# A change to a kernel

A Trainium2 kernel in raw Bass. Each change is traced through the code before it is run; then its result is given, and at the end why.

## The inputs

From the reference program:

~~~python
kernel_name = 'mk_adaln_d1_jaxref_r8_ad3f20'
_drawn_inputs = setup_inputs
def setup_inputs(seed: int=0):
    np.random.seed(seed)
    _w = jnp.asarray
    def _L0_attn_setup():
        import jax, jax.numpy as jnp
        import numpy as np
        NUM_HEADS = 16
        LN_EPS = 1e-05
        key = jax.random.key(seed)
        ks = jax.random.split(key, 5)
        B, S, E = (4, 128, 128)
        x = jax.random.normal(ks[0], (B, S, E), dtype=jnp.float32)
        Wq = jax.random.normal(ks[1], (E, E), dtype=jnp.float32) * E ** (-0.5)
        Wk = jax.random.normal(ks[2], (E, E), dtype=jnp.float32) * E ** (-0.5)
        Wv = jax.random.normal(ks[3], (E, E), dtype=jnp.float32) * E ** (-0.5)
        Wo = jax.random.normal(ks[4], (E, E), dtype=jnp.float32) * E ** (-0.5)
        gamma = jnp.ones((E,), dtype=jnp.float32)
        beta = jnp.zeros((E,), dtype=jnp.float32)
        return {'x': x, 'Wq': Wq, 'Wk': Wk, 'Wv': Wv, 'Wo': Wo, 'gamma': gamma, 'beta': beta}
    _L0_attn_in = _L0_attn_setup()
    def _L0_ffn_setup():
        import jax, jax.numpy as jnp
        import numpy as np
        E, K = (8, 2)
        key = jax.random.key(seed)
        ks = jax.random.split(key, 5)
        B, S, H, I = (2, 128, 128, 512)
        scale_h = 1.0 / np.sqrt(H)
        scale_i = 1.0 / np.sqrt(I)
        return {'hidden_states': jax.random.normal(ks[0], (B, S, H), jnp.float32), 'conf_w': jax.random.normal(ks[1], (E, H), jnp.float32) * 0.1 * scale_h, 'conf_b': jnp.zeros((E,), jnp.float32), 'gate_w': jax.random.normal(ks[2], (E, I, H), jnp.float32) * scale_h, 'up_w': jax.random.normal(ks[3], (E, I, H), jnp.float32) * scale_h, 'down_w': jax.random.normal(ks[4], (E, H, I), jnp.float32) * scale_i, 'wealth': jnp.ones((E,), jnp.float32)}
    _L0_ffn_in = _L0_ffn_setup()
    _L0_c = _w((lambda *s: np.random.randn(*s).astype(np.float32) * 0.05)(8, 128))
    _L0_wmod = _w((lambda *s: np.random.randn(*s).astype(np.float32) * 0.05)(128, 6 * 128) * 128 ** (-0.5))
    _d = {'L0_attn_x': _L0_attn_in['x'], 'L0_attn_Wq': _L0_attn_in['Wq'], 'L0_attn_Wk': _L0_attn_in['Wk'], 'L0_attn_Wv': _L0_attn_in['Wv'], 'L0_attn_Wo': _L0_attn_in['Wo'], 'L0_attn_gamma': _L0_attn_in['gamma'], 'L0_attn_beta': _L0_attn_in['beta'], 'L0_ffn_conf_w': _L0_ffn_in['conf_w'], 'L0_ffn_conf_b': _L0_ffn_in['conf_b'], 'L0_ffn_gate_w': _L0_ffn_in['gate_w'], 'L0_ffn_up_w': _L0_ffn_in['up_w'], 'L0_ffn_down_w': _L0_ffn_in['down_w'], 'L0_ffn_wealth': _L0_ffn_in['wealth'], 'L0_c': _L0_c, 'L0_wmod': _L0_wmod}
    _x0 = _d['L0_attn_x']
    _d['L0_attn_x'] = jax.random.normal(jax.random.fold_in(jax.random.key(seed), 1), (8, 512, 128), dtype=_x0.dtype)
    del _x0
    return _d
def setup_inputs(seed=0):
    import zlib
    import numpy as np
    out = dict(_drawn_inputs(seed))
    spreads = {'L0_attn_gamma': (1.0, 0.2),
     'L0_attn_beta': (0.0, 0.33),
     'L0_ffn_conf_b': (0.0, 0.1),
     'L0_ffn_wealth': (1.0, 0.2)}
    factors = {}
    for name, (base, spread) in spreads.items():
        noise = np.random.default_rng([zlib.crc32(name.encode()), seed]).standard_normal(out[name].shape)
        drawn = base * np.exp(spread * noise) if base else spread * noise
        out[name] = jnp.asarray(drawn.astype(out[name].dtype))
    for name, factor in factors.items():
        out[name] = (out[name] * factor).astype(out[name].dtype)
    return out
~~~

## The kernel

This version passes the check below. Parts that the changes do not touch are left out, as marked.

~~~python
from contextlib import ExitStack
import concourse.bass as bass
from concourse import mybir
ALU = mybir.AluOpType
ACT = mybir.ActivationFunctionType
AX = mybir.AxisListType
F32 = mybir.dt.float32
BF16 = mybir.dt.bfloat16
I32 = mybir.dt.int32
P = 128
B = 8
S = 512
E = 128
H = 16
D = E // H
TB = S // P
G = 4
J = H // G
NT = B * TB
# ... lines 20 to 24 left out
STEPS = B * G
# ... lines 26 to 29 left out
UNITS = 10
NBANKS, TBANKS = 4, 2
CHUNKS = (0, 1, 3, 2)
NX = 8
FF = 512
FC = FF // P
REGION = B * S + P
ROW = 132
TOK = B * S
FTILES = (2 * TOK) // P + NX - 1
PAIR = 2 * TB
YROWS = 2 * TOK + 2 * NX * P + TB
XROWS = NX * REGION + NX * P
U = 6
# ... lines 44 to 49 stand in the diff
        return [(0, k, 3, 512)]
    if k < 8:
# ... lines 52 to 65 left out
def adaln_attention_moe(nc, x, cT, wmod, wqT, wkT, wvT, woT, gamma, beta,
# ... lines 67 to 69 left out
    xd = nc.dram_tensor("dispatched", [XROWS, ROW], F32, kind="Internal").ap()
    yd = nc.dram_tensor("expert_out", [YROWS, E], F32, kind="Internal").ap()
    with ExitStack() as ctx:
        def sb(name, shape, dt=F32):
            return ctx.enter_context(nc.sbuf_tensor(name, shape, dt))
        sems = {}
        def sem(name):
            sems[name] = ctx.enter_context(nc.semaphore(name))
            return sems[name]
        psN = ctx.enter_context(nc.psum_tensor("psN", [P, NBANKS, 512], F32))
        psT = ctx.enter_context(nc.psum_tensor("psT", [P, TBANKS, 512], F32))
        psO = ctx.enter_context(nc.psum_tensor("psO", [P, 512], F32))
        psM = ctx.enter_context(nc.psum_tensor("psM", [P, 512], F32))
        xall = sb("xall", [P, B, TB, E])
# ... lines 84 to 88 left out
        vaug = sb("vaug", [P, TB, H, 32])
# ... lines 90 to 97 left out
        on = sb("on", [P, TB, E])
        onn = sb("onn", [P, TB, E])
        lnT = sb("lnT", [P, S])
        proj = sb("proj", [P, TB, E])
# ... lines 102 to 110 left out
        stO = sb("stO", [P, TB, 6])
        mvO = sb("mvO", [P, TB, 2])
# ... lines 113 to 125 left out
        modbc = sb("modbc", [P, B, 4, E])
# ... lines 127 to 138 left out
        ones = sb("ones", [P, P])
        before_t = sb("before_t", [P, P])
        padtok = sb("padtok", [P, 2 * NX], I32)
# ... lines 142 to 145 left out
        rows = sb("rows", [P, TB, ROW])
        xn2 = sb("xn2", [P, TB, E])
        h2T = sb("h2T", [P, S])
        st2 = sb("st2", [P, TB, 6])
        mv2 = sb("mv2", [P, TB, 2])
        vare2 = sb("vare2", [P, TB])
        rstd2 = sb("rstd2", [P, TB])
        en = sb("en", [P, TB, NX])
        bids, masked_b, t2, t3, first, second, both = (
            sb(n, [P, TB, NX]) for n in ("bids", "masked_b", "t2", "t3", "first", "second", "both"))
        taken = sb("taken", [P, TB + 1, NX])
# ... lines 157 to 161 left out
        base = sb("base", [P, NX])
# ... lines 163 to 165 left out
        thr = sb("thr", [P, NT])
        jv_i = sb("jv_i", [P, FTILES], I32)
        jv = sb("jv", [P, FTILES])
        part_i = sb("part_i", [P, 1], I32)
        part = sb("part", [P, 1])
        ntile = sb("ntile", [P, NX])
# ... lines 172 to 177 stand in the diff
        dsc = [sb(f"dsc{i}", [P, 4]) for i in range(U)]
        dest = [sb(f"dest{i}", [P, 1], I32) for i in range(U)]
        ew_in, fc_in = sem("ew_in"), sem("fc_in")
        f_zero, f_const, f_chain = sem("f_zero"), sem("f_const"), sem("f_chain")
        sr_chain, rsr_chain, rsr_ready, xr_ready = sem("sr_chain"), sem("rsr_chain"), sem("rsr_ready"), sem("xr_ready")
        h2_chain, h2_ready, h2T_full, h2T_ready = sem("h2_chain"), sem("h2_ready"), sem("h2T_full"), sem("h2T_ready")
        z_full, z_ready = sem("z_full"), sem("z_ready")
# ... lines 185 to 190 stand in the diff
        xgT_full, xgT_ready, ew_ready, g_full, u_full, sg_ready, hh_ready = (
            sem("xgT_full"), sem("xgT_ready"), sem("ew_ready"), sem("g_full"), sem("u_full"), sem("sg_ready"),
            sem("hh_ready"))
        y_full, dsc_chain, y_ready = sem("y_full"), sem("dsc_chain"), sem("y_ready")
        y_out = [sem(f"y_out{i}") for i in range(U)]
        yp_in = [sem(f"yp_in{i}") for i in range(B)]
        second_ready, c2_chain, fin_ready = sem("second_ready"), sem("c2_chain"), sem("fin_ready")
        fin_out = sem("fin_out")
        c_in, wm_in, w_in = sem("c_in"), sem("wm_in"), sem("w_in")
        x_in = [sem(f"x_in{b}") for b in range(B)]
        zeroed, ident_ready, consts_ready, vaug_set = sem("zeroed"), sem("ident_ready"), sem("consts_ready"), sem("vaug_set")
        c_exp, c_silu, c_chain = sem("c_exp"), sem("c_silu"), sem("c_chain")
        modT_full, modT_ready, mod8_full, mod8_chain, mod8_ready = (
            sem("modT_full"), sem("modT_ready"), sem("mod8_full"), sem("mod8_chain"), sem("mod8_ready"))
# ... lines 205 to 215 left out
        m_in = [sem(f"m_in{g}") for g in range(G)]
        t_full, exp_done, masked = sem("t_full"), sem("exp_done"), sem("masked")
        pv_done, oT_ready, og_full, og_rec, og_done = (
            sem("pv_done"), sem("oT_ready"), sem("og_full"), sem("og_rec"), sem("og_done"))
        so_chain, rso_chain, rso_ready, onn_ready = sem("so_chain"), sem("rso_chain"), sem("rso_ready"), sem("onn_ready")
        lnT_full, lnT_ready, wo_full, proj_ready, x1_ready = (
            sem("lnT_full"), sem("lnT_ready"), sem("wo_full"), sem("proj_ready"), sem("x1_ready"))
        out_done = sem("out_done")
        banks = [psN[:, i] for i in range(NBANKS)] + [psT[:, i] for i in range(TBANKS)]
        psG, psU, psX = banks[0:2], banks[2:4], banks[5][:, 0:P]
        psY = psO[:, 0:E]
        psF = banks[0:4]
        abs8, clamp8, sign8 = (probs[0:B, 1, i * 4 * E:(i + 1) * 4 * E].rearrange("p (i e) -> p i e", i=4)
# ... lines 229 to 235 stand in the diff
        space_q = [qst_all[:].rearrange("p g j s -> p (g j s)").bitcast(F32), 0]
        def carve(space, *shape):
# ... lines 238 to 245 left out
            return v.rearrange("p (" + " ".join(names) + ") -> p " + " ".join(names),
                               **dict(zip(names, shape)))
# ... lines 248 to 262 stand in the diff
              for b in range(B)]
        def slots_of(b):
            return slots_last if isinstance(b, int) and b == B - 1 else slots
        passed = {e: sem(f"passed_{e}") for e in ("sp", "pe", "dve", "pool")}
        def hold(name, eng, s, value):
            eng.wait_ge(s, value)
            if not isinstance(value, int):
                eng.sem_inc(passed[name], 1)
        def step_at(b, g, n):
            return b + (g + n) // G, (g + n) % G
        def has_earlier(b):
            return not (isinstance(b, int) and b == 0)
# ... lines 275 to 292 left out
        def _(sp):
# ... lines 294 to 325 left out
            def step(b, g):
# ... lines 327 to 336 left out
                if isinstance(b, int) and 1 <= G * b + g <= 6:
                    for i in (2 * (G * b + g - 1), 2 * (G * b + g - 1) + 1):
                        dst, src = ((gu_w[:, :, 0], gateT), (gu_w[:, :, 1], upT), (down_w, downT))[i // 4]
                        e = slice(i % 4 * (NX // 4), (i % 4 + 1) * (NX // 4))
                        sp.dma_start(dst[:, e], src[:, e]).then_inc(ew_in, 16)
# ... lines 342 to 344 left out
            for g in range(G):
                sp.wait_ge(consts_ready, g + 1)
# ... lines 347 to 349 left out
            def tile_in(i, u):
                j = U * i + u
                if not (isinstance(i, int) and i == 0):
                    hold("sp", sp, xgT_full, j - U + 1)
# ... lines 354 to 372 stand in the diff
                tile_in(TURNS - 1, u)
            pairs_in(sp, 0)
            for b in range(B):
                sp.wait_ge(fin_ready, b + 1)
                sp.dma_start(out[b].rearrange("(n p) e -> p n e", p=P), xall[:, b]).then_inc(fin_out, 16)
            sp.wait_ge(fin_out, 16 * B)
        @block.tensor
        def _(pe):
            bank = [None]
            def take(free=None):
                if bank[0] is not None:
                    pe.wait_ge(*bank[0])
                bank[0] = free
# ... lines 386 to 407 left out
            def values(b, g, c):
# ... lines 409 to 415 left out
                base, stride, _ = probs_block(blk)
# ... lines 417 to 422 left out
            def turn_values(b, g):
                take((og_done, 4 * b + g + 1))
                pe.wait_ge(oT_ready, 4 * b + g + 1)
                for n in range(TB):
                    mm = pe.transpose(psM[:, n * P:(n + 1) * P], oT[:, n * P:(n + 1) * P], identf[:])
                mm.then_inc(og_full, 1)
# ... lines 429 to 450 left out
            def turn_attn(b):
                take((lnT_ready, b + 1))
                pe.wait_ge(onn_ready, b + 1)
                for n in range(TB):
                    mm = pe.transpose(psM[:, n * P:(n + 1) * P], onn[:, n, :], identf[:])
                mm.then_inc(lnT_full, 1)
            def project_o(b):
                take((proj_ready, b + 1))
                for n in range(TB):
                    mm = pe.matmul(psM[:, n * P:(n + 1) * P], lnT[:, n * P:(n + 1) * P], wo[:], start=True, stop=True)
                mm.then_inc(wo_full, 1)
# ... lines 462 to 464 left out
            def turn_h(b):
                if h_bank(b) is psM:
                    take((h2T_ready, b + 1))
                pe.wait_ge(h2_ready, b + 1)
                for n in range(TB):
                    mm = pe.transpose(h_bank(b)[:, n * P:(n + 1) * P], rows_of(b)[:, n, 0:E], identf[:])
                mm.then_inc(h2T_full, 1)
            def experts(b):
# ... lines 473 to 482 left out
            def rank(b):
                if h_bank(b) is psM:
                    take((r_chain, LINKS * b + 21))
                else:
                    pe.wait_ge(z_ready, b + 1)
                pe.wait_ge(taken_chain, 5 * b + 6)
# ... lines 489 to 494 stand in the diff
                        nat(*step_at(b, g, 2), k)
                    if k < UNITS:
                        scores(b, g, k)
                    if k == 1 and g == 2 and has_batch(b - 2):
                        rank(b - 2)
# ... lines 500 to 525 left out
                        if g == 1 and k == 6:
                            project_v(b + 1)
# ... lines 528 to 533 stand in the diff
            for i in range(2):
                mm = pe.matmul(psM[:, i * B:(i + 1) * B], wm[:, i * E:(i + 1) * E], csil[:], start=True, stop=True)
            mm.then_inc(modT_full, 1)
            take((mod8_chain, 1))
            pe.matmul(psM[0:B, :], csil[:], wm[:, 2 * E:6 * E], start=True, stop=True).then_inc(mod8_full, 1)
# ... lines 539 to 560 left out
            all_steps(step)
            L = B - 1
# ... lines 563 to 579 stand in the diff
                if not (isinstance(i, int) and j == 0):
                    pe.wait_ge(xgT_ready, j)
                pe.transpose(psX, xg[u][:, 0:E], identf[:]).then_inc(xgT_full, 1)
            def gate_up(i, u):
                j, par = U * i + u, u % 2
# ... lines 585 to 593 left out
            def down(i, u):
# ... lines 595 to 597 left out
                if not (isinstance(i, int) and j == 0):
                    pe.wait_ge(y_ready, j)
                for c in range(FC):
                    mm = pe.matmul(psY, hh[par][:, c * P:(c + 1) * P], down_w[:, bass.ds(e, 1), c, :],
                                   start=(c == 0), stop=(c == FC - 1))
# ... lines 603 to 619 stand in the diff
        @block.scalar
        def _(act):
            act.wait_ge(c_in, 16)
            nc.scalar.activation(cse[:], cs[:], ACT.Exp, scale=-1.0).then_inc(c_exp, 1)
            def h_norm(b, tiles=range(TB)):
                if 0 in tiles:
                    act.wait_ge(rsr_ready, b + 1)
                    if has_earlier(b):
                        act.wait_ge(h2_ready, b)
# ... lines 629 to 643 left out
            def o_norm(b, tiles=range(TB)):
# ... lines 645 to 692 left out
            def keep_attn(b):
                act.wait_ge(lnT_full, b + 1)
                nc.scalar.activation(lnT[:], psM[:], ACT.Identity, scale=gam[:, 0:1], bias=bet[:, 0:1]
                                     ).then_inc(lnT_ready, 1)
# ... lines 697 to 699 left out
            def keep_h(b):
                act.wait_ge(h2T_full, b + 1)
                if has_earlier(b):
                    act.wait_ge(z_full, b)
                nc.scalar.activation(h2T[:], h_bank(b)[:], ACT.Copy).then_inc(h2T_ready, 1)
            def keep_z(b):
                act.wait_ge(z_full, b + 1)
                if has_earlier(b):
                    act.wait_ge(r_chain, LINKS * (b - 1) + 1 if isinstance(b, int) else LINKS * b)
                nc.scalar.activation(en[:].rearrange("p n e -> p (n e)"), h_bank(b)[:, 0:TB * NX], ACT.Exp, scale=-1.0
                                     ).then_inc(z_ready, 1)
            def exp_bids(b):
                act.wait_ge(r_chain, LINKS * b + 16)
                nc.scalar.activation(edbid[:], dbid[:], ACT.Exp).then_inc(ed_ready, 1)
# ... lines 714 to 757 left out
            for b in range(EARLY):
                keep_spread(b, psT[:, b % TBANKS])
            keep_max(0, 0)
            shift_in(1)
            high(1, q_full, qparts, q_hi)
# ... lines 763 to 776 stand in the diff
                if not (isinstance(i, int) and j < 2):
                    act.wait_ge(u_full, j - 1)
                nc.scalar.activation(ew[par][:].rearrange("p k f -> p (k f)"),
                                     gu_w[:, bass.ds(e, 1)].rearrange("p o k f -> p (o k f)"), ACT.Copy).then_inc(ew_ready, 1)
            def silu(i, u):
                j, par = U * i + u, u % 2
                act.wait_ge(g_full, j + 1)
                if not (isinstance(i, int) and j < 2):
                    act.wait_ge(hh_ready, j - 1)
                nc.scalar.activation(sg[par], psG[par], ACT.Silu).then_inc(sg_ready, 1)
            def at(i, u):
                return i + u // U, u % U
            def turn(i, last=False):
                for u in range(LAST if last else U):
                    if not (last and u == LAST - 1):
                        keep_weights(*at(i, u + 1))
                    silu(i, u)
# ... lines 794 to 802 stand in the diff
            for b in range(B):
                act.wait_ge(yp_in[b], 16)
# ... lines 805 to 809 left out
        def _(dve):
# ... lines 811 to 819 left out
            def stats(src, s6, chain, tiles):
                for n in tiles:
                    V.bn_stats(s6[:, n, :], src[:, n, :]).then_inc(chain, 1)
            def mean_var(s6, m2, chain, b, used):
                if used is not None and has_earlier(b):
                    hold("dve", dve, used, b)
                hold("dve", dve, chain, 8 * b + 4)
                for n in range(TB):
                    V.bn_aggr(m2[:, n, :], s6[:, n, :]).then_inc(chain, 1)
            def norm(src, m2, rs, dst, done, tiles):
                for n in tiles:
                    last = V.tensor_scalar(dst[:, n, :], src[:, n, :], m2(n), rs(n), ALU.subtract, ALU.mult)
                if TB - 1 in tiles:
                    last.then_inc(done, 1)
# ... lines 834 to 870 left out
            def normalise(b, g):
# ... lines 872 to 880 left out
            def gate_out(b):
                dve.wait_ge(wo_full, b + 1)
                if not (isinstance(b, int) and b == 0):
                    dve.wait_ge(x1_ready, b)
                nc.vector.tensor_tensor(proj[:], psM[:].rearrange("p (n e) -> p n e", n=TB),
                                        modbc[:, b, 0:1, :].broadcast_to([P, TB, E]), ALU.mult).then_inc(proj_ready, 1)
            def h_stats(b, tiles):
                hold("dve", dve, x1_ready, b + 1)
                stats(xall[:, b], st2, sr_chain, tiles)
            def over(ap, shape):
                return ap.unsqueeze(2).broadcast_to(shape)
            grid = [P, TB, NX]
            def route(b, i):
# ... lines 894 to 963 left out
            def step(b, g):
                for k in range(NAT):
# ... lines 966 to 1012 left out
                    if has_batch(b - 1):
                        if g == 1:
                            if k == 2:
                                hold("dve", dve, og_done, 4 * b)
                                stats(on, stO, so_chain, (0, 1))
                            if k == 3:
                                stats(on, stO, so_chain, (2, 3))
                            if k == 4:
# ... lines 1021 to 1031 stand in the diff
            nc.vector.tensor_copy(modT[:, 0, :], psM[:, 0:B]).then_inc(modT_ready, 1)
            dve.wait_ge(mod8_full, 1)
            nc.vector.tensor_copy(mod8[:].rearrange("p i e -> p (i e)"), psM[0:B, :]).then_inc(mod8_chain, 1)
# ... lines 1035 to 1051 left out
            for i in (0, 3):
                nc.vector.scalar_tensor_tensor(out=mod8[:, i, :], in0=sign8[:, i, :], scalar=-1.0, in1=clamp8[:, i, :],
                                               op0=ALU.add, op1=ALU.mult).then_inc(mod8_chain, 1)
            nc.vector.tensor_scalar_add(mod8[:, 2, :], mod8[:, 2, :], 1.0).then_inc(mod8_chain, 1)
            dve.wait_ge(mod8_chain, 10)
            nc.vector.nop().then_inc(mod8_ready, 1)
# ... lines 1058 to 1060 left out
            for dst, src in ((pri, pri_i), (base, base_i), (thr, thr_i), (jv, jv_i), (part, part_i), (tok, tok_i)):
                link(V.tensor_copy(dst[:], src[:]))
# ... lines 1063 to 1068 stand in the diff
            for k in range(NAT):
                maxima(0, 0, k)
# ... lines 1071 to 1078 left out
            residue(1, q_hi, qparts, qres, q_r1, q_parts)
            middle(1, qres, qparts, q_r1, q_mid)
# ... lines 1081 to 1136 stand in the diff
                if not (isinstance(i, int) and j < 2):
                    dve.wait_ge(u_full, j - 1)
                V.tensor_copy(xgT[par], psX).then_inc(xgT_ready, 1)
            def multiply(i, u):
                j, par = U * i + u, u % 2
                dve.wait_ge(sg_ready, j + 1)
                dve.wait_ge(u_full, j + 1)
                if not (isinstance(i, int) and j < 2):
                    dve.wait_ge(y_full, j - 1)
                V.tensor_tensor(hh[par], sg[par], psU[par], ALU.mult).then_inc(hh_ready, 1)
            def weights(i, u):
# ... lines 1148 to 1154 left out
                V.scalar_tensor_tensor(out=d[:, 0:1], in0=m[:, C_E0:C_E0 + 1], scalar=e, in1=m[:, C_W0:C_W0 + 1],
                                       op0=ALU.is_equal, op1=ALU.mult).then_inc(dsc_chain, 1)
                V.scalar_tensor_tensor(out=d[:, 1:2], in0=m[:, C_E0:C_E0 + 1], scalar=e, in1=m[:, C_W1:C_W1 + 1],
                                       op0=ALU.not_equal, op1=ALU.mult).then_inc(dsc_chain, 1)
                V.tensor_scalar(d[:, 2:3], m[:, C_E0:C_E0 + 1], e, float(TB), ALU.not_equal, ALU.mult).then_inc(dsc_chain, 1)
                dve.wait_ge(dsc_chain, 5 * j + 3)
                V.tensor_tensor(d[:, 3:4], d[:, 0:1], d[:, 1:2], ALU.add).then_inc(dsc_chain, 1)
                V.tensor_tensor(dest[u][:], d[:, 2:3], m[:, C_TOK:C_TOK + 1], ALU.add).then_inc(dsc_chain, 1)
            def weigh(i, u):
                j = U * i + u
                dve.wait_ge(y_full, j + 1)
                dve.wait_ge(dsc_chain, 5 * j + 5)
# ... lines 1167 to 1183 stand in the diff
            for b in range(B):
                dve.wait_ge(second_ready, b + 1)
                total = psF[b % len(psF)].rearrange("p (n e) -> p n e", n=TB)
                V.tensor_tensor(total, total, yp[b][:, 0], ALU.add).then_inc(c2_chain, 1)
# ... lines 1188 to 1191 left out
        def _(pool):
# ... lines 1193 to 1226 left out
            def o_inv(b):
                inv_shift(mvO, vareO, rstdO, shiftO, so_chain, onn_ready, rso_chain, rso_ready, b)
            def h_inv(b):
                inv_shift(mv2, vare2, rstd2, shift2, sr_chain, xr_ready, rsr_chain, rsr_ready, b)
            def low(b, res, parts, mid, done):
                hold("pool", pool, mid, b + 1)
                gp.tensor_tensor(parts[:, 2, :], res[:], parts[:, 1, :], ALU.subtract).then_inc(done, 1)
            def mask(b, g, c):
                base, stride, units = probs_block(CHUNKS[c])
# ... lines 1236 to 1239 left out
            def add_attn(b):
                hold("pool", pool, proj_ready, b + 1)
                gp.tensor_tensor(xall[:, b], xall[:, b], proj[:], ALU.add).then_inc(x1_ready, 1)
            def h_scale(b):
                hold("pool", pool, xr_ready, b + 1)
# ... lines 1245 to 1257 stand in the diff
                    hold("pool", pool, taken_chain, 5 * b + 2 + n)
                    gp.tensor_tensor(taken[:, n + 1], taken[:, n], both[:, n], ALU.add).then_inc(taken_chain, 1)
            def scatter(b, tiles):
                hold("pool", pool, r_chain, LINKS * (b + 1))
                for n in tiles:
                    for k in range(2):
                        gp.indirect_dma_start(xd[:, :], bass.IndirectOffsetOnAxis(ap=slots_of(b)[:, k, n:n + 1], axis=0),
                                              rows_of(b)[:, n, :], None).then_inc(dispatched, 16)
# ... lines 1266 to 1311 left out
            gp.iota(padtok[:], pattern=[[P, 2 * NX]], base=2 * TOK, channel_multiplier=1).then_inc(f_const, 1)
            low(0, qres, qparts, q_mid, q_parts)
            low(0, kres, kparts, k_mid, k_parts)
# ... lines 1315 to 1335 stand in the diff
                send(TURNS - 1, u)
            for b in range(B):
                pool.wait_ge(c2_chain, 2 * b + 2)
                gp.tensor_tensor(xall[:, b], xall[:, b], yp[b][:, 0], ALU.add).then_inc(fin_ready, 1)
# ... lines 1340 to 1372 left out
~~~

## The check

Each version is built for the chip and then run in the instruction-level simulator with its race detector on. The run must end, and the outputs must be finite and agree with the reference within bounds. A version can fail by a data race, a semaphore race, a deadlock, NaN or inf, wrong values, a read of memory that it has not written, or a refusal by the build. The simulator fills memory that was never written with NaN and refuses most reads of bytes that still belong to an earlier tile.

## Change 1, to the kernel above

~~~diff
--- before.py
+++ after.py
@@ -44,6 +44,11 @@
 TURNS = -(-FTILES // U)
 LAST = FTILES - U * (TURNS - 1)
 LINKS = 27
+HEAD = 5
+FULL_B = 5
+N1 = U * HEAD
+N2 = FTILES - N1
+assert N1 * P <= 2 * S * FULL_B - NX * (P - 1)
 C_TOK, C_E0, C_W0, C_W1 = 128, 129, 130, 131
 def nat_blocks(k):
     if k < 4:
@@ -172,6 +177,12 @@
         cums = [sb(f"cums{i}", [P, 4 + NX]) for i in range(2)]
         counts = sb("counts", [P, NX])
         padslots = sb("padslots", [P, NX], I32)
+        full_base = sb("full_base", [P, NX])
+        nfull = sb("nfull", [P, NX])
+        nhead = sb("nhead", [P, NX + 1])
+        passed_by = sb("passed_by", [P, N2 * NX])
+        tile_used = sb("tile_used", [P, N2])
+        tile_row = sb("tile_row", [P, N2])
         tile_e = sb("tile_e", [P, FTILES])
         tile_row_i = sb("tile_row_i", [P, FTILES], I32)
         tile_w_i = sb("tile_w_i", [P, FTILES], I32)
@@ -185,6 +196,7 @@
         taken_chain = sem("taken_chain")
         r_chain, ed_ready, slot_full, count_full = (
             sem("r_chain"), sem("ed_ready"), sem("slot_full"), sem("count_full"))
+        head_counted = sem("head_counted")
         dispatch_ready, tiles_ready, dispatched, pads_out = (
             sem("dispatch_ready"), sem("tiles_ready"), sem("dispatched"), sem("pads_out"))
         xg_in = [sem(f"xg_in{i}") for i in range(U)]
@@ -229,7 +241,6 @@
                                for i in range(3))
         wm = probs[:, 0, 0:6 * E]
         rowsel = down_w[0:B, NX - 2:NX].rearrange("p e c f -> p (e c f)").rearrange("p (b t) -> p b t", b=B)
-        space_v = [vaug[:].rearrange("p n h c -> p (n h c)"), 0]
         space_p = [probs[:, 1, :], 0]
         space_w = [probs[:, 0, :], 0]
         space_k = [kst_all[:].rearrange("p g j s -> p (g j s)").bitcast(F32), 0]
@@ -248,15 +259,13 @@
         sg, hh = ([carve(space_p, FF) for _ in range(2)] for _ in range(2))
         ew = [carve(space_w, 2, FF) for _ in range(2)]
         xgT = [carve(space_p, P) for _ in range(2)]
-        passed_by, passed_n = (carve(space_p, FTILES, NX) for _ in range(2))
-        over_thr = carve(space_v, NX, NT)
-        tile_used, tile_row = (carve(space_v, FTILES) for _ in range(2))
+        over_thr = passed_by[:, 0:NX * NT].rearrange("p (e i) -> p e i", e=NX)
         xg = [carve(space_k, ROW) for _ in range(U)]
         ysb = [carve(space_k, E) for _ in range(U)]
         padrows = carve(space_q, 2 * NX, ROW)
         rows_last = carve(space_k, TB, ROW)
         def h_bank(b):
-            return psN[:, 0] if isinstance(b, int) and b == B - 2 else psM
+            return psT[:, 0] if isinstance(b, int) and b == B - 2 else psM
         def rows_of(b):
             return rows_last if isinstance(b, int) and b == B - 1 else rows
         yp = [probs[:, b // 4, b % 4 * 2 * TB * E:(b % 4 + 1) * 2 * TB * E].rearrange("p (k n e) -> p k n e", k=2, n=TB)
@@ -354,19 +363,26 @@
                     hold("sp", sp, dsc_chain, 5 * (j - U + 1))
                 row = sp.value_load(tile_row_i[0:1, bass.ds(j, 1)], min_val=0, max_val=XROWS - P)
                 sp.dma_start(xg[u], xd[bass.ds(row, P), :]).then_inc(xg_in[u], 16)
-            sp.wait_ge(dispatch_ready, 1)
-            sp.dma_start(xd[NX * REGION:XROWS, :].rearrange("(n p) c -> p n c", p=P), padrows[:, NX:, :]
-                         ).then_inc(pads_out, 16)
-            sp.wait_ge(dispatch_ready, 2)
-            for e in range(NX):
+            def pads_out_of(e):
+                if e == 0:
+                    sp.wait_ge(dispatch_ready, 1)
+                    sp.dma_start(xd[NX * REGION:XROWS, :].rearrange("(n p) c -> p n c", p=P), padrows[:, NX:, :]
+                                 ).then_inc(pads_out, 16)
+                    sp.wait_ge(dispatch_ready, 2)
                 row = sp.value_load(padslots[0:1, e:e + 1], min_val=0, max_val=XROWS - P)
                 sp.dma_start(xd[bass.ds(row, P), :], padrows[:, e, :]).then_inc(pads_out, 16)
+            sp.wait_ge(dispatched, 16 * 2 * TB * FULL_B)
+            sp.wait_ge(t_full, UNITS * (STEPS - 2))
+            sp.wait_ge(tiles_ready, 1)
+            for j in range(N1):
+                tile_in(*divmod(j, U))
+                if N1 - 7 <= j < N1 - 3:
+                    pads_out_of(2 * (j - N1 + 7))
+                    pads_out_of(2 * (j - N1 + 7) + 1)
             sp.wait_ge(pads_out, 16 * (1 + NX))
-            sp.wait_ge(tiles_ready, 1)
+            sp.wait_ge(tiles_ready, 2)
             sp.wait_ge(dispatched, 16 * 2 * NT)
-            for u in range(U):
-                tile_in(0, u)
-            with sp.Fori(1, TURNS - 1) as i:
+            with sp.Fori(HEAD, TURNS - 1) as i:
                 for u in range(U):
                     tile_in(i, u)
             for u in range(LAST):
@@ -489,6 +505,14 @@
                 pe.matmul(h_bank(b)[:, 0:TB * NX], before_t[:], both[:].rearrange("p n e -> p (n e)"), start=True, stop=False)
                 pe.matmul(h_bank(b)[:, 0:TB * NX], ones[:], taken[:, 0:TB].rearrange("p n e -> p (n e)"),
                           start=False, stop=True).then_inc(slot_full, 1)
+            def count_head():
+                take((head_counted, 1))
+                pe.wait_ge(taken_chain, 5 * FULL_B + 1)
+                pe.matmul(psM[:, 0:NX], ones[:], taken[:, TB], start=True, stop=True).then_inc(count_full, 1)
+            def count_all():
+                take()
+                pe.wait_ge(taken_chain, 5 * B + 1)
+                pe.matmul(psM[:, 0:NX], ones[:], taken[:, TB], start=True, stop=True).then_inc(count_full, 1)
             def step(b, g):
                 for k in range(NAT):
                     if there(b, g, 2):
@@ -528,6 +552,8 @@
                     if has_batch(b - 1):
                         if g == 2 and k == 7:
                             project_o(b - 1)
+                    if (b, g, k) == (B - 1, 0, 6):
+                        count_head()
             pe.wait_ge(wm_in, 16)
             pe.wait_ge(c_silu, 1)
             take((modT_ready, 1))
@@ -563,17 +589,25 @@
             turn_values(L, 2)
             for c in range(1, TB):
                 values(L, 3, c)
-            turn_values(L, 3)
-            turn_attn(L)
-            turn_h(L - 1)
-            project_o(L)
-            experts(L - 1)
-            turn_h(L)
-            rank(L - 1)
-            experts(L)
-            rank(L)
-            take()
-            pe.matmul(psM[:, 0:NX], ones[:], taken[:, TB], start=True, stop=True).then_inc(count_full, 1)
+            def between(j):
+                if j == 0:
+                    turn_values(L, 3)
+                if j == 3:
+                    turn_attn(L)
+                    turn_h(L - 1)
+                if j == 4:
+                    project_o(L)
+                if j == 5:
+                    experts(L - 1)
+                if j == 9:
+                    turn_h(L)
+                if j == 10:
+                    rank(L - 1)
+                    experts(L)
+                if j == 15:
+                    rank(L)
+                if j == 17:
+                    count_all()
             def turn_in(i, u):
                 j, par = U * i + u, u % 2
                 pe.wait_ge(xg_in[u], 16 * (i + 1))
@@ -603,17 +637,23 @@
                 mm.then_inc(y_full, 1)
             def at(i, u):
                 return i + u // U, u % U
-            def turn(i, first=False, last=False):
+            def turn(i, last=False):
                 for u in range(LAST if last else U):
                     if not (last and u == LAST - 1):
                         turn_in(*at(i, u + 1))
                     gate_up(i, u)
-                    if not (first and u < 1):
-                        down(*at(i, u - 1))
+                    down(*at(i, u - 1))
             pe.wait_ge(tiles_ready, 1)
+            pe.wait_ge(exp_done, UNITS * STEPS)
             turn_in(0, 0)
-            turn(0, first=True)
-            with pe.Fori(1, TURNS - 1) as i:
+            for j in range(N1):
+                turn_in(*divmod(j + 1, U))
+                gate_up(*divmod(j, U))
+                between(j)
+                if j > 0:
+                    down(*divmod(j - 1, U))
+            pe.wait_ge(tiles_ready, 2)
+            with pe.Fori(HEAD, TURNS - 1) as i:
                 turn(i)
             turn(TURNS - 1, last=True)
             down(TURNS - 1, LAST - 1)
@@ -763,14 +803,24 @@
             all_steps(step)
             h_norm(B - 2, (2, 3))
             keep_values(B - 1, 3)
-            o_norm(B - 1)
-            keep_attn(B - 1)
-            keep_h(B - 2)
-            keep_z(B - 2)
-            exp_bids(B - 2)
-            keep_h(B - 1)
-            keep_z(B - 1)
-            exp_bids(B - 1)
+            L = B - 1
+            def between(j):
+                if j == 2:
+                    o_norm(L)
+                if j == 3:
+                    keep_attn(L)
+                    keep_h(L - 1)
+                if j == 6:
+                    keep_z(L - 1)
+                if j == 7:
+                    h_norm(L)
+                if j == 9:
+                    keep_h(L)
+                if j == 10:
+                    exp_bids(L - 1)
+                    keep_z(L)
+                if j == 14:
+                    exp_bids(L)
             def keep_weights(i, u):
                 j, par = U * i + u, u % 2
                 e = act.value_load(tile_w_i[0:1, bass.ds(j, 1)], min_val=0, max_val=NX - 1)
@@ -794,9 +844,15 @@
             nc.scalar.preload_act_table(ACT.Silu)
             act.wait_ge(ew_in, 16 * 12)
             act.wait_ge(tiles_ready, 1)
+            act.wait_ge(pv_done, TB * (STEPS - 1))
             keep_weights(0, 0)
-            turn(0)
-            with act.Fori(1, TURNS - 1) as i:
+            for j in range(N1):
+                if j == N1 - 1:
+                    act.wait_ge(tiles_ready, 2)
+                keep_weights(*divmod(j + 1, U))
+                silu(*divmod(j, U))
+                between(j)
+            with act.Fori(HEAD, TURNS - 1) as i:
                 turn(i)
             turn(TURNS - 1, last=True)
             pairs_in(act, 1)
@@ -1021,11 +1077,62 @@
                                 mean_var(stO, mvO, so_chain, b - 1, onn_ready)
                         if g == 2 and k == 8:
                             gate_out(b - 1)
+                    if (b, g, k) == (B - 1, 0, 7):
+                        dve.wait_ge(count_full, 1)
+                        V.tensor_tensor(counts[:], psM[:, 0:NX], full_base[:], ALU.subtract).then_inc(head_counted, 1)
+                    if (b, g, k) == (B - 1, 2, 4):
+                        dve.wait_ge(head_counted, 1)
+                        tiles_of(nfull)
+                        running(nfull)
+                    if (b, g, k) == (B - 1, 2, 6):
+                        head_shares()
+                    if (b, g, k) == (B - 1, 2, 9):
+                        table(slice(0, N1), nfull, None)
+                        V.nop().then_inc(tiles_ready, 1)
+                    if (b, g, k) == (B - 1, 3, 6):
+                        dve.wait_ge(t_full, UNITS * (STEPS - 1))
+                        link(V.memset(padrows[:, :, 0:C_E0], 0.0))
+                        link(V.memset(padrows[:, :, C_E0], -1.0))
+                        link(V.memset(padrows[:, :, C_W0:], 0.0))
+                        V.tensor_copy(padrows[:, :, C_TOK], padtok[:]).then_inc(dispatch_ready, 1)
             links = [0]
             def link(ins):
                 ins.then_inc(f_chain, 1)
                 links[0] += 1
                 dve.wait_ge(f_chain, links[0])
+            def tiles_of(n):
+                link(V.tensor_tensor(over_thr, over(counts[:], [P, NX, NT]), thr[:].unsqueeze(1).broadcast_to([P, NX, NT]),
+                                     ALU.is_gt))
+                link(V.tensor_reduce(n[:], over_thr, axis=AX.X, op=ALU.add))
+            def running(n):
+                link(V.tensor_copy(cums[0][:, 4:], n[:, 0:NX]))
+                a, c = cums
+                for sh in (1, 2, 4):
+                    link(V.tensor_tensor(c[:, 4:], a[:, 4:], a[:, 4 - sh:4 + NX - sh], ALU.add))
+                    a, c = c, a
+            def head_shares():
+                own = nhead[:, 0:NX]
+                link(V.tensor_tensor(own, nfull[:], cums[1][:, 4:], ALU.subtract))
+                link(V.tensor_scalar(own, own, float(N1), 0.0, ALU.add, ALU.max))
+                link(V.tensor_tensor(own, own, nfull[:], ALU.min))
+            def table(js, n, first):
+                w = js.stop - js.start
+                wide = [P, w, NX]
+                v = passed_by[:, 0:w * NX].rearrange("p (j e) -> p j e", e=NX)
+                used, row = tile_used[:, 0:w], tile_row[:, 0:w]
+                link(V.tensor_tensor(v, over(jv[:, 0:w], wide), cums[1][:, 4:].unsqueeze(1).broadcast_to(wide), ALU.is_ge))
+                link(V.tensor_reduce(tile_e[:, js], v, axis=AX.X, op=ALU.add))
+                link(V.tensor_tensor(v, v, n[:].unsqueeze(1).broadcast_to(wide), ALU.mult))
+                link(V.tensor_reduce(used, v, axis=AX.X, op=ALU.add))
+                if first is None:
+                    link(V.tensor_tensor(used, jv[:, 0:w], used, ALU.subtract))
+                else:
+                    link(V.scalar_tensor_tensor(out=used, in0=jv[:, 0:w], scalar=first, in1=used, op0=ALU.add,
+                                                op1=ALU.subtract))
+                link(V.tensor_scalar(row, tile_e[:, js], float(REGION), None, ALU.mult))
+                link(V.scalar_tensor_tensor(out=tile_row_i[:, js], in0=used, scalar=float(P), in1=row,
+                                            op0=ALU.mult, op1=ALU.add))
+                link(V.tensor_scalar(tile_w_i[:, js], tile_e[:, js], float(NX - 1), None, ALU.min))
             x_stats(0)
             dve.wait_ge(modT_full, 1)
             nc.vector.tensor_scalar_add(modT[:, 1, :], psM[:, B:2 * B], 1.0).then_inc(c_chain, 1)
@@ -1063,6 +1170,10 @@
             link(V.tensor_scalar(part0[:], part[:], 0.0, None, ALU.is_equal))
             link(V.tensor_scalar(taken[:, TB], base[:], part0[:, 0:1], None, ALU.mult))
             V.nop().then_inc(taken_chain, 1)
+            link(V.tensor_scalar_add(full_base[:], base[:], float(P) - 0.5))
+            link(V.memset(cums[0][:, 0:4], 0.0))
+            link(V.memset(cums[1][:, 0:4], 0.0))
+            link(V.memset(nhead[:, NX:], 0.0))
             dve.wait_ge(fc_in, 48)
             for b in range(1, 4):
                 x_stats(b)
@@ -1081,56 +1192,57 @@
             all_steps(step)
             L = B - 1
             normalise(L, 2)
-            normalise(L, 3)
-            hold("dve", dve, og_done, 4 * B)
-            stats(on, stO, so_chain, range(TB))
-            mean_var(stO, mvO, so_chain, L, onn_ready)
-            gate_out(L)
-            dve.wait_ge(proj_ready, B)
-            V.tensor_tensor(xall[:, L], xall[:, L], proj[:], ALU.add).then_inc(x1_ready, 1)
-            h_stats(L, range(TB))
-            mean_var(st2, mv2, sr_chain, L, rsr_ready)
-            for i in range(8):
-                route(L - 1, i)
-            dve.wait_ge(rsr_chain, 3 * B)
-            norm(xall[:, L], lambda n: mv2[:, n, 0:1], lambda n: rstd2[:, n:n + 1], xn2, xr_ready, range(TB))
-            dve.wait_ge(xr_ready, B)
-            V.tensor_tensor(xn2[:], xn2[:], modbc[:, L, 2:3, :].broadcast_to([P, TB, E]), ALU.mult).then_inc(h2_chain, 1)
-            dve.wait_ge(h2_chain, B)
-            V.tensor_tensor(rows_of(L)[:, :, 0:E], xn2[:], modbc[:, L, 1:2, :].broadcast_to([P, TB, E]), ALU.add).then_inc(h2_ready, 1)
-            for i in range(8, LINKS):
-                route(L - 1, i)
-            link(V.memset(padrows[:, :, 0:C_E0], 0.0))
-            link(V.memset(padrows[:, :, C_E0], -1.0))
-            link(V.memset(padrows[:, :, C_W0:], 0.0))
-            V.tensor_copy(padrows[:, :, C_TOK], padtok[:]).then_inc(dispatch_ready, 1)
-            for i in range(LINKS):
-                route(L, i)
-            dve.wait_ge(count_full, 1)
-            link(V.tensor_copy(padslots[:], psM[:, 0:NX]))
-            V.nop().then_inc(dispatch_ready, 1)
-            link(V.tensor_tensor(counts[:], psM[:, 0:NX], base[:], ALU.subtract))
-            link(V.tensor_tensor(over_thr, over(counts[:], [P, NX, NT]), thr[:].unsqueeze(1).broadcast_to([P, NX, NT]),
-                                 ALU.is_gt))
-            link(V.tensor_reduce(ntile[:], over_thr, axis=AX.X, op=ALU.add))
-            link(V.memset(cums[0][:, 0:4], 0.0))
-            link(V.memset(cums[1][:, 0:4], 0.0))
-            link(V.tensor_copy(cums[0][:, 4:], ntile[:]))
-            a, c = cums
-            for sh in (1, 2, 4):
-                link(V.tensor_tensor(c[:, 4:], a[:, 4:], a[:, 4 - sh:4 + NX - sh], ALU.add))
-                a, c = c, a
-            wide = [P, FTILES, NX]
-            link(V.tensor_tensor(passed_by, over(jv[:], wide), a[:, 4:].unsqueeze(1).broadcast_to(wide), ALU.is_ge))
-            link(V.tensor_reduce(tile_e[:], passed_by, axis=AX.X, op=ALU.add))
-            link(V.tensor_tensor(passed_n, passed_by, ntile[:].unsqueeze(1).broadcast_to(wide), ALU.mult))
-            link(V.tensor_reduce(tile_used, passed_n, axis=AX.X, op=ALU.add))
-            link(V.tensor_tensor(tile_used, jv[:], tile_used, ALU.subtract))
-            link(V.tensor_scalar(tile_row, tile_e[:], float(REGION), None, ALU.mult))
-            link(V.scalar_tensor_tensor(out=tile_row_i[:], in0=tile_used, scalar=float(P), in1=tile_row,
-                                        op0=ALU.mult, op1=ALU.add))
-            link(V.tensor_scalar(tile_w_i[:], tile_e[:], float(NX - 1), None, ALU.min))
-            V.nop().then_inc(tiles_ready, 1)
+            def ahead(j):
+                if j == 5:
+                    gate_out(L)
+                    dve.wait_ge(proj_ready, B)
+                    V.tensor_tensor(xall[:, L], xall[:, L], proj[:], ALU.add).then_inc(x1_ready, 1)
+                if j == 6:
+                    h_stats(L, range(TB))
+                    mean_var(st2, mv2, sr_chain, L, rsr_ready)
+                if j == 7:
+                    for i in range(5):
+                        route(L - 1, i)
+                if j == 8:
+                    for i in range(5, 10):
+                        route(L - 1, i)
+                if j == 9:
+                    for i in range(10, 16):
+                        route(L - 1, i)
+                if j == 11:
+                    for i in range(16, LINKS):
+                        route(L - 1, i)
+                if j == 12:
+                    for i in range(5):
+                        route(L, i)
+                if j == 13:
+                    for i in range(5, 10):
+                        route(L, i)
+                if j == 14:
+                    for i in range(10, 16):
+                        route(L, i)
+                if j == 16:
+                    for i in range(16, LINKS):
+                        route(L, i)
+                if j == 18:
+                    dve.wait_ge(count_full, 2)
+                    link(V.tensor_copy(padslots[:], psM[:, 0:NX]))
+                    V.nop().then_inc(dispatch_ready, 1)
+                    link(V.tensor_tensor(counts[:], psM[:, 0:NX], base[:], ALU.subtract))
+                    tiles_of(ntile)
+                if j == 19:
+                    link(V.tensor_tensor(nfull[:], ntile[:], nhead[:, 0:NX], ALU.subtract))
+                    running(nfull)
+                    link(V.tensor_tensor(nfull[:], ntile[:], nhead[:, 1:], ALU.subtract))
+                if j == 20:
+                    table(slice(N1, FTILES), nfull, nhead[:, 0:1])
+                    V.nop().then_inc(tiles_ready, 1)
+            def behind(j):
+                if j == 0:
+                    normalise(L, 3)
+                    dve.wait_ge(og_done, 4 * B)
+                    stats(on, stO, so_chain, range(TB))
+                    mean_var(stO, mvO, so_chain, L, onn_ready)
             def keep_tile(i, u):
                 j, par = U * i + u, u % 2
                 dve.wait_ge(xgT_full, j + 1)
@@ -1167,17 +1279,23 @@
                 V.tensor_scalar(ysb[u], psY, dsc[u][:, 3:4], None, ALU.mult).then_inc(y_ready, 1)
             def at(i, u):
                 return i + u // U, u % U
-            def turn(i, first=False, last=False):
+            def turn(i, last=False):
                 for u in range(LAST if last else U):
                     if not (last and u == LAST - 1):
                         keep_tile(*at(i, u + 1))
                     multiply(i, u)
-                    if not (first and u < 1):
-                        weigh(*at(i, u - 1))
+                    weigh(*at(i, u - 1))
                     weights(i, u)
             keep_tile(0, 0)
-            turn(0, first=True)
-            with dve.Fori(1, TURNS - 1) as i:
+            for j in range(N1):
+                keep_tile(*divmod(j + 1, U))
+                ahead(j)
+                multiply(*divmod(j, U))
+                behind(j)
+                if j > 0:
+                    weigh(*divmod(j - 1, U))
+                weights(*divmod(j, U))
+            with dve.Fori(HEAD, TURNS - 1) as i:
                 turn(i)
             turn(TURNS - 1, last=True)
             weigh(TURNS - 1, LAST - 1)
@@ -1245,13 +1363,15 @@
                 gp.tensor_tensor(xn2[:], xn2[:], modbc[:, b, 2:3, :].broadcast_to([P, TB, E]), ALU.mult).then_inc(h2_chain, 1)
             def h_shift(b):
                 hold("pool", pool, h2_chain, b + 1)
-                if has_earlier(b):
+                if has_earlier(b) and rows_of(b) is rows:
                     hold("pool", pool, dispatched, 16 * 2 * TB * b)
                 gp.tensor_tensor(rows_of(b)[:, :, 0:E], xn2[:], modbc[:, b, 1:2, :].broadcast_to([P, TB, E]), ALU.add).then_inc(h2_ready, 1)
             def count(b):
                 if has_earlier(b):
                     hold("pool", pool, slot_full, b)
                 hold("pool", pool, taken_chain, 5 * b + 1)
+                if b == FULL_B:
+                    pool.wait_ge(count_full, 1)
                 gp.tensor_copy(taken[:, 0], taken[:, TB]).then_inc(taken_chain, 1)
                 hold("pool", pool, r_chain, LINKS * b + 15)
                 for n in range(TB):
@@ -1315,21 +1435,38 @@
             x_inv(slice(1, 2), 2)
             low(1, qres, qparts, q_mid, q_parts)
             all_steps(step)
-            scatter(B - 3, (2, 3))
-            o_inv(B - 1)
-            h_scale(B - 2)
-            h_shift(B - 2)
-            h_inv(B - 1)
-            count(B - 2)
-            scatter(B - 2, (0, 1, 2))
-            count(B - 1)
-            scatter(B - 2, (3,))
-            scatter(B - 1, range(TB))
+            L = B - 1
+            scatter(L - 2, (2, 3))
+            h_scale(L - 1)
+            o_inv(L)
+            h_shift(L - 1)
+            def ahead(j):
+                if j == 5:
+                    h_inv(L)
+                if j == 6:
+                    h_scale(L)
+                    h_shift(L)
+                if j == 8:
+                    count(L - 1)
+                if j == 10:
+                    scatter(L - 1, (0,))
+                if j == 11:
+                    scatter(L - 1, (1,))
+                if j == 12:
+                    scatter(L - 1, (2,))
+                if j == 13:
+                    count(L)
+                    scatter(L - 1, (3,))
+                if 16 <= j < 16 + TB:
+                    scatter(L, (j - 16,))
             def send(i, u):
                 hold("pool", pool, y_ready, U * i + u + 1)
                 gp.indirect_dma_start(yd[:, :], bass.IndirectOffsetOnAxis(ap=dest[u][:, 0:1], axis=0),
                                       ysb[u], None).then_inc(y_out[u], 16)
-            with pool.Fori(0, TURNS - 1) as i:
+            for j in range(N1):
+                ahead(j)
+                send(*divmod(j, U))
+            with pool.Fori(HEAD, TURNS - 1) as i:
                 for u in range(U):
                     send(i, u)
             for u in range(LAST):
~~~

### Trace

1. Hunks in order.
- Constants: HEAD=5, N1=30, N2=71-30=41, with an assert.
- New SBUF: `full_base`, `nfull`, `nhead`, `passed_by`, `tile_used`, `tile_row`. New semaphore: `head_counted`.
- `over_thr` becomes a view of `passed_by`. `h_bank(6)` moves from psN[:,0] to psT[:,0].
- SP: 30 static tile loads behind `dispatched` 640, `t_full` 300 and `tiles_ready` 1. Pad writes fall at j=23..26.
- PE: `count_head`, `count_all`, `between(j)`. ACT: `between(j)`, where `h_norm(L)` replaces DVE's norm.
- DVE: head table inside step (7,2), padrows in step (7,3), `ahead` and `behind`.
- Pool: `h_shift` guard, `count` wait, `ahead(j)`.

2. Sizes. FTILES = 8192/128+7 = 71, TURNS = 12, LAST = 5. The assert reads 3840 <= 5120-1016 = 4104, so it holds. `passed_by` has 328 columns; `over_thr` needs 8*32 = 256, the head table 240 and the tail 328. All fit. Growth is 435 floats, or 1740 bytes; the total is not printed.

3. Head arithmetic. `full_base` = base+127.5, so counts minus thr is positive exactly when an expert's count reaches 128(i+1), taking `thr` as multiples of P (its fill is left out). `nfull` is then the number of full tiles. `running` goes cums0→cums1→cums0→cums1, and the readers use `cums[1]`. The zero columns 0:4 are set before the loop. `nhead` = min(max(nfull-C+30,0),nfull) is the share of the first 30 tiles, and sum(nfull) >= 33 by the assert's bound.

4. Tail arithmetic. `running(nfull)` uses rem = ntile-nhead. Then `nfull` = ntile_e - nhead_(e+1). Summing over the passed experts gives sum(rem)+nhead_0-nhead_e. Row index = j'+nhead_0 minus that = j'-sum(rem)+nhead_e, which is right. For e=8, `nhead[:,8]`=0 gives spare tiles 0..6, inside the NX*P rows. `jv[:,0:41]` restarts at 0 as required.

5. Does `count_head` see batches 0..4 exactly? It waits for `taken_chain` 26: initial 1 plus 5 per batch. `count(5)` would overwrite taken, but waits `count_full` 1. `rank(4)` already needs 26 in step (6,2), so that wait adds no cycle. PSUM: `take((head_counted,1))` first waits for psM's previous owner, and later users wait for DVE's read. The psM users around (7,0,6) are left out, so a cycle against DVE's wait at (7,0,7) cannot be excluded from print.

6. Is `dispatched` 640 ambiguous, since scatter DMAs finish piecemeal? Increments beyond 640 come from scatter(5). It follows `h_shift(5)` on Pool, which holds for 640 itself because `rows_of(5)` is rows. Therefore 640 means all of batches 0..4. The removed hold for L leaves scatters 6 and 7 overlapping; the printed wait above them is 1024, the full total.

7. DRAM. Head tile reads cover the first nhead_e*128 rows of each expert, all of batches 0..4. Later scatters write later slots, and pads start at the final counts. The byte ranges are disjoint. A detector working on whole `xd` would object, but pad writes and scatters to `xd` were already mutually unordered.

8. Aliases. xg lies at the start of `kst_all` and is loaded after `t_full` 300, that is after steps 0..29. padrows (2112 floats of `qst_all`) is set after `t_full` 310. With one slot of 1024 floats per g, xg sits in slot 0, ysb ends at 1560 and padrows ends in slot 2, consistent with those waits. The shapes are left out. If the slots were by step parity, xg would overwrite a live operand. ysb and rows_last are written only after PE has passed the last scores. ew waits `pv_done` 124; sg, hh and xgT follow PE's transposes and matmuls, issued after the last values.

9. PSUM banks. psG/psU are psN 0..3, psX is psT 1, `h_bank(6)` is psT 0, psY is psO. PE waits `exp_done` 320 before psX or psT 0 is rewritten. `down(0)` comes at j=1, after `turn_values(L,3)` at j=0 waited `oT_ready` 32, so psO has been read. No two engines meet in a bank.

10. Ring at j=0..7.
- PE j=0 turns values, DVE `behind(0)` normalises and takes stats, Pool `o_inv(L)` follows, ACT j=2 runs `o_norm`.
- PE j=3 `turn_attn` waits `onn_ready`; ACT j=3 fills lnT; PE j=4 projects; DVE j=5 gates and sets `x1_ready`.
- DVE j=6 takes stats; Pool j=5 `h_inv` waits for it with sends 0..4 out. DVE needs send(0) only at `weigh(6)` or `weights(6)`, so it proceeds.
- ACT j=7 `h_norm(L)` waits `rsr_ready` 8 and `h2_ready` 7. Pool j=6 waits `xr_ready` 8, sends 0..5 out. DVE can reach j=10 without send(6). No cycle.

11. Ring at j=8..20.
- Pool j=8 `count(6)` needs `r_chain` 177; DVE reaches 178 at j=9, needing `keep_tile(10)`, from PE j=9.
- PE j=9 `turn_h(L)` needs Pool j=6. ACT j=9 `keep_h(L)` follows.
- PE j=10 `rank(6)` needs `taken_chain` 36, from Pool j=8. ACT j=10 `exp_bids(6)` needs 178. DVE j=11 finishes route(6).
- Pool j=10 scatter needs 189, from DVE j=11; DVE there needs only sends up to 7.
- Pool j=13 `count(7)` needs 204, from DVE j=14; DVE needs send(7) by then. ACT j=14 needs 205, the same. PE j=15 `rank(L)`; DVE j=16 finishes at 216.
- PE j=17 `count_all` waits 210 through `take()` and `taken_chain` 41. DVE j=18 reads it.
- SP j=23 waits `dispatch_ready` 2 with tiles 0..23 issued, more than DVE j=18 needs.

12. Handover. PE j=29 does `turn_in(30)`, whose load follows `tiles_ready` 2; it reads no table. `down(28)` uses a head entry. ACT waits `tiles_ready` 2 before `keep_weights(30)`. `table(30:71)` writes columns that SP, PE and ACT do not read until then. The loops start at HEAD=5, and `at(5,-1)` = (4,5). Counts line up.

13. Is the removed DVE norm replaced? `h_norm(L)` on ACT covers all tiles, as it does for other batches. `h_scale`/`h_shift` on Pool set `h2_chain` 8 and `h2_ready` 8. The xn2 rewrite waits `h2_ready` 7.

14. `(b, g, k) == (B - 1, 0, 6)` and `b == FULL_B` compare without `isinstance`. With a register b the outcome depends on the builder's equality; an ordinary object compares unequal. Unseen, left open.

15. Operands: `first` is a [P,1] fp32 pointer scalar in SBUF; psM is the only PSUM input of the counts subtraction; Pool's new operands are all SBUF. Every new DVE result used next is followed by a `link` wait, or for `counts` at (7,0,7) by the wait on `head_counted`, which meets the stale-scalar warning of the Trainium skill's VectorE page.

16. Weighing. No fault follows from the printed lines. The riskiest new access is the early read of `xd` into xg, closed by `sp.wait_ge(dispatched, 16 * 2 * TB * FULL_B)` for the rows and `t_full` for the alias. Residual risks are the hidden psM order at (7,0,6), the kst/qst slot layout and symbolic equality. The forecast is a pass.

Verdict before the run: it passes the check (chance of passing: 77 in 100).

### Result

The version passed the check. It also gave the right result on a Trainium2 chip.

## Why change 1 passed

A near version deadlocked:

~~~text
DeadlockException: Deadlock detected!
simulate(): machine quiescent with 14 timeline(s) still parked — deadlock:
  Core 0: PL waits for an instruction of its own.
  The program has branches, so an instruction said to be still to come may never run.
  Core 0: PL is stuck at I-12747 (TensorTensor, kernel.py:1368): dispatched (Sem123) is 768 and must be >= 896. PL I-12779 (DMACopy, kernel.py:1384) would add 16, but comes 17 instructions after this wait, on the same engine; 15 more instructions would add to it.
  Core 0: PE is stuck at I-5251 (Matmult, kernel.py:486): h2_ready (Sem110) is 7 and must be >= 8. PL I-12747 (TensorTensor, kernel.py:1368) would add 1, but PL is stuck at it.
[cut]
~~~

From that version to this one:

~~~diff
--- before.py
+++ after.py
@@ -1364,5 +1364,5 @@
             def h_shift(b):
                 hold("pool", pool, h2_chain, b + 1)
-                if has_earlier(b):
+                if has_earlier(b) and rows_of(b) is rows:
                     hold("pool", pool, dispatched, 16 * 2 * TB * b)
                 gp.tensor_tensor(rows_of(b)[:, :, 0:E], xn2[:], modbc[:, b, 1:2, :].broadcast_to([P, TB, E]), ALU.add).then_inc(h2_ready, 1)
~~~

The easiest place to break was the move of the last batch's shift from DVE to Pool. Before the change DVE wrote `rows_of(L)` with no wait on `dispatched`. Now Pool calls `h_shift(L)` at `j == 6`, while the scatters of batch 6 stand later in the same program, at `j` 10 to 13.

With the old guard `if has_earlier(b):`, `h_shift(7)` waits for 16·2·4·7 = 896. Only batches 0 to 5 have been scattered by then: 6·128 = 768. The message prints exactly this: `dispatched` "is 768 and must be >= 896", with the next DMACopy 17 instructions later on the same engine, and 15 more after it. That makes the 16 DMAs of batches 6 and 7. PE's wait for `h2_ready` 8, which fits `turn_h(L)`, hangs on the same instruction.

`and rows_of(b) is rows` drops the wait for batch 7 alone. It may be dropped because the wait protects `rows` from being overwritten while a scatter still reads it, and batch 7 writes `rows_last`, a separate carve of `space_k`. Batch 6 still writes `rows` and still waits for 768. The deciding rule comes from the code and the message: an in-order engine cannot wait for increments that it issues itself later.

The trace in hindsight. The forecast was right. The reasons cover most of the risk but not its centre. Step 6 mentions "The removed hold for L" only for overlapping scatters. Neither step 6 nor step 10 says that the hold would ask for 896 when 768 is all Pool has issued, nor that `rows_last` makes its removal safe.

Steps 5, 8 and 14 rested on left-out lines or a guess: the psM users near (7,0,6), the slot layout of `kst_all` and `qst_all`, and comparison of a register `b`. The passing run shows no deadlock or reported race from them in the simulator. The right result on the chip agrees for that run, without proving the layout. Steps 10 and 11 rightly find no cycle.

To carry over. When work moves to another engine's in-order program, compare each wait's value with the increments that program has issued by that point. Then check whether the buffer guarded by the wait is the one this call writes.
